# A change to a kernel

A Trainium2 kernel in Tile. Each change is traced through the code before it is run; then its result is given, and at the end why.

## The inputs

From the reference program:

~~~python
kernel_name = 'mk_vit_tower_d2_tok_img256_9cb0e7'
~~~

The reference program's inputs, by name, type and shape:

~~~text
x: float32 [4, 3, 224, 224]
L0_tok_ln1_g: float32 [192]
L0_tok_ln1_b: float32 [192]
L0_tok_W1: float32 [192, 256]
L0_tok_b1: float32 [256]
L0_tok_ln2_g: float32 [256]
L0_tok_ln2_b: float32 [256]
L0_tok_Wp1: float32 [256, 256]
L0_tok_bp1: float32 [256]
L0_tok_lnp_g: float32 [256]
L0_tok_lnp_b: float32 [256]
L0_tok_Wp2: float32 [256, 256]
L0_tok_bp2: float32 [256]
L0_attn_gamma: float32 [256]
L0_attn_beta: float32 [256]
L0_attn_Wq: float32 [256, 256]
L0_attn_Wk: float32 [256, 256]
L0_attn_Wv: float32 [256, 256]
L0_attn_Wg: float32 [256, 256]
L0_attn_bg: float32 [256]
L0_attn_Wo: float32 [256, 256]
L0_attn_bo: float32 [256]
L0_ffn_router_w1: float32 [256, 128]
L0_ffn_router_b1: float32 [128]
L0_ffn_router_w2: float32 [128, 6]
L0_ffn_router_b2: float32 [6]
L0_ffn_expert_w1: float32 [6, 256, 256]
L0_ffn_expert_b1: float32 [6, 256]
L0_ffn_expert_w2: float32 [6, 256, 256]
L0_ffn_expert_b2: float32 [6, 256]
L0_ffn_expert_w3: float32 [6, 256, 256]
L0_ffn_expert_b3: float32 [6, 256]
L1_attn_W_qkv: float32 [256, 768]
L1_attn_b_qkv: float32 [768]
L1_attn_W_out: float32 [256, 256]
L1_attn_b_out: float32 [256]
L1_ffn_sW1: float32 [256, 256]
L1_ffn_sb1: float32 [256]
L1_ffn_sW2: float32 [256, 128]
L1_ffn_sb2: float32 [128]
L1_ffn_sW3: float32 [128, 256]
L1_ffn_sb3: float32 [256]
L1_ffn_eW1: float32 [4, 256, 128]
L1_ffn_eb1: float32 [4, 128]
L1_ffn_eW2: float32 [4, 128, 64]
L1_ffn_eb2: float32 [4, 64]
L1_ffn_eW3: float32 [4, 64, 256]
L1_ffn_eb3: float32 [4, 256]
L1_ffn_gW: float32 [256, 4]
L1_ffn_gb: float32 [4]
~~~

## The kernel

This version passes the check below. Parts that the changes do not touch are left out, as marked.

~~~python
import math
from contextlib import ExitStack
import concourse.bass as bass
import concourse.tile as tile
from concourse import mybir
from concourse.masks import make_identity
from concourse._compat import with_exitstack
F32 = mybir.dt.float32
I32 = mybir.dt.int32
AF = mybir.ActivationFunctionType
ALU = mybir.AluOpType
AX = mybir.AxisListType
P = 128
TT = 112
NI = 4
TPI = 7
NT = NI * TPI
SEQ = TPI * TT
TOK = NI * SEQ
REP = 3
D = 256
PATCH = 8
CH = 3
# ... lines 24 to 26 left out
GT = 4
GN = GT * TT
HALF = SEQ // 2
E0 = 6
E1 = 4
BLK = 256
NBLK = (2 * TOK - E0) // BLK + E0
QMAX = -(-TOK // BLK)
CAP = QMAX * BLK
DUMMY = E0 * CAP
XROWS = DUMMY + BLK
EW = 6 * D + 4
HEADS = 8
CHEAD = D // HEADS
@with_exitstack
def tile_vit_tower(ctx: ExitStack, tc: tile.TileContext, a: dict, out: bass.AP):
    nc = tc.nc
    const = ctx.enter_context(tc.tile_pool(name="const", bufs=1))
    res = ctx.enter_context(tc.tile_pool(name="res", bufs=1))
    small = ctx.enter_context(tc.tile_pool(name="small", bufs=3))
    layer0 = ctx.enter_context(ExitStack())
    wts = layer0.enter_context(tc.tile_pool(name="wts", bufs=1, side="right"))
    psum = ctx.enter_context(tc.tile_pool(name="psum", bufs=7, space=bass.MemoryType.PSUM))
    psum_s = ctx.enter_context(tc.tile_pool(name="psum_s", bufs=1, space=bass.MemoryType.PSUM))
# ... lines 51 to 53 left out
    def copy_out(dst, src):
        turn[0] += 1
        if turn[0] % 2:
            nc.scalar.copy(dst, src)
        else:
            nc.vector.tensor_copy(dst, src)
# ... lines 60 to 67 left out
    eps = const.tile([P, 1], F32, tag="eps", name="eps")
# ... lines 69 to 73 left out
    headmask = const.tile([P, P], F32, tag="headmask", name="headmask")
# ... lines 75 to 78 left out
    rank = {}
    for n in (E0, E1):
        rank[n] = const.tile([P, n], F32, tag=f"rank{n}", name=f"rank{n}")
        for j in range(n):
            nc.vector.memset(rank[n][:, j : j + 1], float(n - j))
    allones = const.tile([TT, TT], F32, tag="allones", name="allones")
    nc.gpsimd.memset(allones, 1.0)
    before = const.tile([TT, TT], F32, tag="before", name="before")
# ... lines 87 to 90 left out
    base0 = const.tile([TT, E0], F32, tag="base0", name="base0")
    for e in range(E0):
        nc.vector.memset(base0[:, e : e + 1], float(CAP * e))
    NQ = QMAX * E0
# ... lines 95 to 109 left out
    pt = ps_tile("ptable")
# ... lines 111 to 113 left out
    rows = {}
    plan = []
    def want(key, src, n, width=P):
        rows[key] = sum(k for _, k, _ in plan)
        plan.append((src, n, width))
    for key, name in (
        ("ln2_g", "L0_tok_ln2_g"), ("ln2_b", "L0_tok_ln2_b"), ("lnp_g", "L0_tok_lnp_g"),
        ("lnp_b", "L0_tok_lnp_b"), ("gamma", "L0_attn_gamma"), ("beta", "L0_attn_beta"),
        ("bg", "L0_attn_bg"), ("router_b1", "L0_ffn_router_b1"), ("sb1", "L1_ffn_sb1"),
        ("sb2", "L1_ffn_sb2"),
    ):
        want(key, a[name].rearrange("(r p) -> r p", p=P), a[name].shape[0] // P)
    want("bv", a["L1_attn_b_qkv"][2 * D : 3 * D].rearrange("(r p) -> r p", p=P), 2)
    want("eb1_0", a["L0_ffn_expert_b1"].rearrange("e (r p) -> (e r) p", p=P), 2 * E0)
    want("eb2_0", a["L0_ffn_expert_b2"].rearrange("e (r p) -> (e r) p", p=P), 2 * E0)
    want("eb1_1", a["L1_ffn_eb1"], E1)
    want("eb2_1", a["L1_ffn_eb2"].rearrange("(r i) k -> r (i k)", i=2), E1 // 2)
    nrows = sum(k for _, k, _ in plan)
    stage = const.tile([nrows, P], F32, tag="stage", name="stage")
    nc.vector.memset(stage, 0.0)
    r0 = 0
    for src, n, width in plan:
        nc.gpsimd.dma_start(out=stage[r0 : r0 + n, :width], in_=src)
        r0 += n
# ... lines 138 to 143 stand in the diff
        nc.gpsimd.dma_start(out=t, in_=src.partition_broadcast(TT))
        return t
    def weight(pool, key, src, p=P, eng=nc.sync):
        k, n = src.shape
        t = pool.tile([p, k // p, n], F32, tag=key, name=key)
        eng.dma_start(out=t, in_=src.rearrange("(c p) n -> p c n", p=p))
# ... lines 150 to 156 stand in the diff
    for b in range(NI):
        for c in range(CH):
            eng = nc.sync if (b * CH + c) % 2 else nc.scalar
            eng.dma_start(
                out=img[b * HP : (b + 1) * HP, c].rearrange("h p w q -> h (p w q)"),
                in_=a["x"][b, c].rearrange("(h p) w -> h (p w)", p=PATCH),
            )
    dram = ctx.enter_context(tc.tile_pool(name="dram", bufs=1, space=bass.MemoryType.DRAM))
    xrows = dram.tile([XROWS, D], F32, tag="xrows", name="xrows")
    yrows = dram.tile([XROWS, D], F32, tag="yrows", name="yrows")
    ln1 = tokp.tile([2, PD], F32, tag="ln1", name="ln1")
    nc.gpsimd.dma_start(out=ln1[:1], in_=a["L0_tok_ln1_g"].unsqueeze(0))
    nc.gpsimd.dma_start(out=ln1[1:], in_=a["L0_tok_ln1_b"].unsqueeze(0))
# ... lines 170 to 174 left out
        nc.sync.dma_start(out=W1[p0 : p0 + f1 - f0, i, :], in_=by_ch[c, s0 : s0 + f1 - f0, :])
    b1 = spread(tokp, "b1", a["L0_tok_b1"])
    Wp1 = weight(tokp, "Wp1", a["L0_tok_Wp1"])
    bp1 = spread(tokp, "bp1", a["L0_tok_bp1"])
    Wp2 = weight(tokp, "Wp2", a["L0_tok_Wp2"])
# ... lines 180 to 200 stand in the diff
        n = min(8, (XROWS - r) // P)
        for rows_ in (xrows, yrows):
            nc.sync.dma_start(
                out=rows_[r : r + n * P, :].rearrange("(p k) d -> p (k d)", k=n),
                in_=nothing[:, : n * D],
            )
    h = res.tile([TT, NT, D], F32, tag="h", name="h")
    wk = res.tile([TT, 2, NT], F32, tag="wk", name="wk")
    pos = res.tile([TT, 2, NT], I32, tag="pos", name="pos")
    def ln_stats(src, n, twice=False):
        st = small.tile([TT, GT, 6], F32, tag="st", name="st")
        mv = small.tile([TT, GT, 2], F32, tag="mv", name="mv")
        for j in range(n):
            nc.vector.bn_stats(st[:, j, :], src(j))
            nc.vector.bn_aggr(mv[:, j, :], st[:, j, :])
# ... lines 216 to 226 left out
    def normalised(src, n, twice=False):
        mv, r = ln_stats(src, n, twice)
        xn = norm[0].tile([TT, GT, D], F32, tag="xn", name="xn")
        for j in range(n):
            nc.vector.tensor_scalar(
                xn[:, j, :], src(j), mv[:, j, 0:1], r[:, j : j + 1], ALU.subtract, ALU.mult
            )
        return xn
    def transposed(xn, n, put):
        for c in range(2):
            pt = ps_tile("pt")
            for j in range(n):
                nc.tensor.transpose(
                    pt[:, j * TT : (j + 1) * TT], xn[:, j, c * P : (c + 1) * P], ident[:TT, :TT]
                )
            put(c, pt[:, : n * TT])
    def mm_t(n, w, wcols, xT, name, chunks=2):
        pm = ps_tile(name)
        for c in range(chunks):
            nc.tensor.matmul(
                pm[: wcols.stop - wcols.start, :n], w[:, c, wcols], xT(c),
                start=(c == 0), stop=(c == chunks - 1),
            )
        return pm[: wcols.stop - wcols.start, :n]
    def mm_rows(tiles, xT, w, name, chunks=2):
        pm = ps_tile(name)[:TT].rearrange("p (t d) -> p t d", t=2)
        for i, t in enumerate(tiles):
            for c in range(chunks):
                nc.tensor.matmul(
                    pm[:, i, :], xT(c, t), w[:, c, :], start=(c == 0), stop=(c == chunks - 1)
                )
        return pm[:, : len(tiles), :]
    def over(vec, n):
        return vec.unsqueeze(1).to_broadcast([TT, n, vec.shape[1]])
    def halves(tiles):
        return [tiles[i : i + 2] for i in range(0, len(tiles), 2)]
    groups = [list(range(g, g + GT)) for g in range(0, NT, GT)]
    def cut(t0, n):
        return slice(t0 * TT, (t0 + n) * TT)
    with tc.tile_pool(name="tokw", bufs=2) as work:
# ... lines 267 to 278 left out
            r = work.tile([TT, GT], F32, tag="pr", name="pr")
# ... lines 280 to 327 left out
        with tc.manual_schedule(engines={mybir.EngineType.DVE, mybir.EngineType.PE}):
# ... lines 329 to 336 left out
                    pc = ps_tile("pc")
# ... lines 338 to 340 left out
        def added(pm_of, dst, bias, stats):
            st = mv = None
            if stats:
                st = small.tile([TT, GT, 6], F32, tag="st", name="st")
                mv = small.tile([TT, GT, 2], F32, tag="mv", name="mv")
            for two in halves(range(GT)):
                pm = pm_of(two)
# ... lines 348 to 357 left out
        def rows_of(y, stats):
            mv, r = stats
            nc.vector.reciprocal(r, r)
            xn = work.tile([TT, GT, D], F32, tag="xn", name="xn")
# ... lines 362 to 367 left out
        def turned_rows(xn, func, g, b):
            xT = work.tile([P, 2, GN], F32, tag=f"xT{g}", name=f"xT{g}")
            def put(c, pt):
                nc.scalar.activation(xT[:, c, :], pt, func, scale=col(g, c), bias=col(b, c))
            transposed(xn, GT, put)
            return xT
        second, third = {}, {}
        for g in range(len(groups) + 2):
# ... lines 376 to 379 left out
            if g < len(groups):
                t0 = groups[g][0]
# ... lines 382 to 386 left out
            if 1 <= g <= len(groups):
                y2 = work.tile([TT, GT, D], F32, tag="y2", name="y2", bufs=1)
                stats2 = added(
                    lambda two: mm_rows(two, lambda c, j: tT[:, c, cut(j, 1)], Wp1, "pwp1"),
                    y2, bp1, True,
                )
            if g < len(groups):
                second[g] = rows_of(y, stats)
            if g >= 2:
                t2 = groups[g - 2][0]
                added(
                    lambda two: mm_rows(two, lambda c, j: sT[:, c, cut(j, 1)], Wp2, "pwp2"),
                    h[:, t2 : t2 + GT, :], bp2, False,
                )
# ... lines 401 to 493 stand in the diff
        def t3(tag, e=E):
            return small.tile([TT, GT, e], F32, tag=f"{tag}{E}", name=tag)[:, :n, :]
        def t2(tag):
            return small.tile([TT, GT], F32, tag=tag, name=tag)[:, :n]
        rk = rank[E][:TT].unsqueeze(1).to_broadcast([TT, n, E])
        m = t2("m")
        nc.vector.tensor_reduce(m, lg, AX.X, ALU.max)
        nc.vector.tensor_tensor(lg, lg, b(m), ALU.subtract)
        p = t3("p")
        nc.scalar.activation(p, lg, AF.Exp)
        z = t2("z")
        nc.vector.tensor_reduce(z, p, AX.X, ALU.add)
        nc.vector.reciprocal(z, z)
        nc.vector.tensor_tensor(p, p, b(z), ALU.mult)
# ... lines 508 to 510 left out
        left = p
        for k in range(2):
            mk = t2(f"mk{k}")
            nc.vector.tensor_reduce(mk, left, AX.X, ALU.max)
            sel = t3(f"sel{k}")
# ... lines 516 to 520 left out
            if k == 0:
                left = t3("left")
                nc.vector.scalar_tensor_tensor(left, sel, -2.0, p, ALU.mult, ALU.add)
        sel = chosen[0]
# ... lines 525 to 527 left out
        nc.vector.reciprocal(z, z)
        w = t3("w", E + 1)
        nc.vector.memset(w[:, :, E : E + 1], 1.0)
        nc.vector.tensor_tensor(w[:, :, :E], ex, b(z), ALU.mult)
        return w
    def weights_t(pool, w, n, E):
        pw = psum_s.tile([P, 512], F32, tag="pss", name="pw")
        for j in range(n):
            nc.tensor.transpose(pw[:E, j * TT : (j + 1) * TT], w[:, j, :E], ident[:TT, :TT])
        wT = pool.tile([8, GN], F32, tag="wT", name="wT")
        nc.vector.tensor_copy(wT[:E, : n * TT], pw[:E, : n * TT])
        return wT[:E]
    def layer_input(pool, t0, n, name):
        xn = normalised(lambda j: h[:, t0 + j, :], n)
# ... lines 542 to 559 stand in the diff
        nc.vector.tensor_reduce(mean, qkw, AX.X, ALU.add)
        nc.vector.tensor_scalar(mean, mean, 1.0 / D, None, ALU.mult)
        nc.vector.tensor_tensor(
            qkw, qkw, mean.unsqueeze(3).to_broadcast([P, 2, 2, D]), ALU.subtract
        )
        qkb = bqkv[:, : 2 * D].rearrange("p (i d) -> p i d", i=2)
        meanb = w1p.tile([TT, 2], F32, tag="meanb", name="meanb")
        nc.vector.tensor_reduce(meanb, qkb, AX.X, ALU.add)
        nc.vector.tensor_scalar(meanb, meanb, 1.0 / D, None, ALU.mult)
        nc.vector.tensor_tensor(
            qkb, qkb, meanb.unsqueeze(2).to_broadcast([TT, 2, D]), ALU.subtract
        )
        WvT = w1p.tile([P, 2, D], F32, tag="WvT", name="WvT")
        pt = ps_tile("pwv").rearrange("p (k i) -> p k i", k=2)
        for k in range(2):
            for c in range(2):
                nc.tensor.transpose(
                    pt[:, k, c * P : (c + 1) * P],
                    Wqkv[:, c, 2 * D + k * P : 2 * D + (k + 1) * P], ident,
                )
        nc.vector.tensor_copy(WvT, pt)
        Wvo = w1p.tile([P, 2, D], F32, tag="Wvo", name="Wvo")
        for c in range(2):
            pw = ps_tile("pwvo")[:, :D]
            for k in range(2):
                nc.tensor.matmul(
                    pw, WvT[:, k, c * P : (c + 1) * P], Wout[:, k, :],
                    start=(k == 0), stop=(k == 1),
                )
            nc.scalar.copy(Wvo[:, c, :], pw)
        bvs = w1p.tile([P, 2, P], F32, tag="bvs", name="bvs")
        for k in range(2):
            nc.vector.tensor_copy(bvs[:, k, :], col("bv", k).to_broadcast([P, P]))
        bvo = w1p.tile([P, D], F32, tag="bvo", name="bvo")
        pw = ps_tile("pbvo")[:, :D]
        for k in range(2):
            nc.tensor.matmul(pw, bvs[:, k, :], Wout[:, k, :], start=(k == 0), stop=(k == 1))
        nc.vector.tensor_copy(bvo, pw)
# ... lines 598 to 735 stand in the diff
        )
        used = small.tile([NQ, 1], F32, tag="used", name="used", bufs=1)
        nc.vector.tensor_tensor(used, pn[:NQ, :1], tcol[:, 0:1], ALU.is_gt)
        pp = psum_s.tile([P, 512], F32, tag="pss", name="pplace")
        nc.tensor.matmul(pp[:NQ, :1], before[:NQ, :NQ], used, start=True, stop=True)
        place = small.tile([NQ, 1], F32, tag="place", name="place", bufs=1)
        nc.vector.tensor_copy(place, pp[:NQ, :1])
        here = small.tile([NQ, NBLK], F32, tag="here", name="here", bufs=1)
        nc.vector.tensor_scalar(here, blk, place, used, ALU.is_equal, ALU.mult)
        pm = psum_s.tile([P, 512], F32, tag="pss", name="pmeta")
        for k in range(3):
            nc.tensor.matmul(
                pm[:1, k * NBLK : (k + 1) * NBLK], tcol[:, k + 1 : k + 2], here,
                start=True, stop=True,
            )
# ... lines 751 to 756 stand in the diff
    eW1 = [weight(fw1, f"eW1_{e}", a["L1_ffn_eW1"][e]) for e in range(E1)]
    eW2 = fw1.tile([P, E1, 64], F32, tag="eW2", name="eW2")
    nc.sync.dma_start(out=eW2, in_=a["L1_ffn_eW2"].rearrange("e k n -> k e n"))
    eW3 = fw1.tile([P, E1 // 2, D], F32, tag="eW3", name="eW3")
    nc.sync.dma_start(out=eW3, in_=a["L1_ffn_eW3"].rearrange("(r i) k n -> (i k) r n", i=2))
    gW = weight(fw1, "gW", a["L1_ffn_gW"])
    gb = spread(fw1, "gb", a["L1_ffn_gb"])
    lastb = fw1.tile([E1 + 1, D], F32, tag="lastb", name="lastb")
    nc.gpsimd.dma_start(out=lastb[:E1], in_=a["L1_ffn_eb3"])
    nc.gpsimd.dma_start(out=lastb[E1 : E1 + 1], in_=a["L1_ffn_sb3"].unsqueeze(0))
    halfsel = fw1.tile([E1, E1 // 2, P], F32, tag="halfsel", name="halfsel")
# ... lines 768 to 775 left out
    lina = linear.enter_context(tc.tile_pool(name="lina", bufs=2, reuse_waits="tile"))
# ... lines 777 to 779 left out
    xTs, qTs, uks, qks, sums, gs, kvos, stats, ys = ({} for _ in range(9))
    def fetch(u):
        if u >= len(units):
            return
        b, j0, n = units[u]
        y = ys[u] = lina.tile([TT, GT, 2, D], F32, tag="ys", name="ys", bufs=3)
        for j in range(n):
            for k in range(2):
                t = b * TPI + j0 + j
                got = nc.gpsimd.indirect_dma_start(
                    out=y[:, j, k, :], out_offset=None, in_=yrows[:, :],
                    in_offset=bass.IndirectOffsetOnAxis(ap=pos[:, k, t : t + 1], axis=0),
                )
                tc.add_to_no_dep_group("fetched", got.ins)
    def stats_one(u, j):
        if u >= len(units) or j >= units[u][2]:
            return
        b, j0, n = units[u]
# ... lines 798 to 803 left out
        if j == 0:
            st = small.tile([TT, GT, 6], F32, tag="st", name="st")
            mv = small.tile([TT, GT, 2], F32, tag="mv", name="mv")
            stats[u] = st, mv
        st, mv = stats[u]
# ... lines 809 to 813 left out
        b, j0, n = units[u]
        t0 = b * TPI + j0
        st, mv = stats.pop(u)
# ... lines 817 to 830 left out
        xT = xTs[u] = lina.tile([P, 2, GN], F32, tag="lxT", name="lxT", bufs=4)
        transposed(xas[u % 4], n, lambda c, pt: copy_out(xT[:, c, : n * TT], pt))
    work = layer0.enter_context(
        tc.tile_pool(name="blocks", bufs=2, side="right", reuse_waits="tile")
# ... lines 835 to 868 left out
        pt = ps_tile("ptb").rearrange("p (c n) -> p c n", c=2)
# ... lines 870 to 874 left out
        xT = inT[i] = work.tile([P, 2, BLK], F32, tag="xTb", name="xTb")
# ... lines 876 to 879 left out
        dst = work.tile([P, 2, BLK], F32, tag=f"hb{k}", name=f"hb{k}")
# ... lines 881 to 896 left out
        pm = ps_tile("pyb").rearrange("p (t d) -> p t d", t=2)
# ... lines 898 to 910 left out
        put = nc.sync.dma_start(
            out=yrows[bass.ds(rowof.pop(i), BLK), :].rearrange("(t p) d -> p t d", p=P), in_=y
        )
        tc.declare_no_dep(put.ins, group="fetched", reason="other rows")
    after = {}
    for u, (b, j0, n) in enumerate(units[:3]):
        last = (b * TPI + j0 + n) * TT
        after[u] = min(NBLK, E0 * -(-last // BLK)) - 1
    assert after[0] < after[1] < after[2] == NBLK - 1
    with tc.manual_schedule(engines={mybir.EngineType.DVE, mybir.EngineType.SP}):
# ... lines 921 to 944 left out
    lin = linear.enter_context(tc.tile_pool(name="lin", bufs=2, reuse_waits="tile"))
    def q_k(u):
        n = units[u][2]
        xT = xTs[u]
        qk = qks[u] = lin.tile([TT, GT, 2 * D], F32, tag="qk", name="qk")
        ss = small.tile([TT, GT, 2], F32, tag="ss", name="ss")
        s4 = small.tile([TT, GT], F32, tag="s4", name="s4")
        junk = lin.tile([TT, D], F32, tag="junk", name="junk", bufs=1)
# ... lines 953 to 970 left out
        b, j0, n = units[u]
# ... lines 972 to 989 left out
        b, j0, n = units[u]
        if j0 == 0:
            acc = sums[b] = lin.tile([TT, 2, D], F32, tag="acc", name="acc")
# ... lines 993 to 1000 left out
        qT = qTs[u] = lin.tile([P, 2, GN], F32, tag="lqT", name="lqT", bufs=3)
        transposed(qks.pop(u), n, lambda c, pt: copy_out(qT[:, c, : n * TT], pt))
    def k_x(b):
        acc = sums.pop(b)
        pn = psum_s.tile([P, 512], F32, tag="pss", name="pn")
# ... lines 1006 to 1029 left out
        pt = ps_tile("pgT").rearrange("p (i c) -> p i c", i=2)
# ... lines 1031 to 1051 left out
        b, j0, n = units[u]
        xT, qT, kvo = xTs.pop(u), qTs.pop(u), kvos[b]
        for two in halves(range(n)):
# ... lines 1055 to 1097 left out
    with tc.tile_pool(name="ffn1", bufs=2) as work:
        norm[0] = work
        nxt = layer_input(work, 0, GT, "xT1")
        for tiles in groups:
            t0 = tiles[0]
            xT = nxt
            pg = psum_s.tile([P, 512], F32, tag="pss", name="pgate")
# ... lines 1105 to 1122 left out
            s2 = work.tile([P, GN], F32, tag="rT", name="s2")
# ... lines 1124 to 1187 left out
~~~

## The check

Each version is built for the chip and then run in the instruction-level simulator with its race detector on. The run must end, and the outputs must be finite and agree with the reference within bounds. A version can fail by a data race, a semaphore race, a deadlock, NaN or inf, wrong values, a read of memory that it has not written, or a refusal by the build. The simulator fills memory that was never written with NaN and refuses most reads of bytes that still belong to an earlier tile. Tile gives a tile its slot at its first write; tiles of one tag take their slots in the order in which the code first writes them, while other ready work may be reordered; a deadlock over slots is found when the kernel is built.

## Change 1, to the kernel above

~~~diff
--- before.py
+++ after.py
@@ -138,6 +138,8 @@
     cols = const.tile([P, nrows], F32, tag="cols", name="cols")
     def col(key, i=0, n=P):
         return cols[:n, rows[key] + i : rows[key] + i + 1]
+    def col2(key):
+        return cols[:, rows[key] : rows[key] + 2]
     def spread(pool, key, src):
         n = src.shape[0]
         t = pool.tile([TT, n], F32, tag=key, name=key)
@@ -150,7 +152,7 @@
         return t
     attention = ctx.enter_context(ExitStack())
     attw = attention.enter_context(tc.tile_pool(name="attw", bufs=1))
-    norm = [attention.enter_context(tc.tile_pool(name="norm", bufs=2))]
+    norm = [None]
     tok = ctx.enter_context(ExitStack())
     tokp = tok.enter_context(tc.tile_pool(name="tok", bufs=1))
     img = tokp.tile([TT, CH, PATCH, HP, PATCH], F32, tag="img", name="img")
@@ -180,21 +182,14 @@
     bp2 = spread(tokp, "bp2", a["L0_tok_bp2"])
     Wk = weight(attw, "Wk", a["L0_attn_Wk"])
     Wv = weight(attw, "Wv", a["L0_attn_Wv"])
+    bo = spread(attw, "bo", a["L0_attn_bo"])
     Wq = weight(attw, "Wq", a["L0_attn_Wq"])
     Wg = weight(attw, "Wg", a["L0_attn_Wg"])
     Wo = weight(attw, "Wo", a["L0_attn_Wo"])
-    bo = spread(attw, "bo", a["L0_attn_bo"])
     rw1 = weight(wts, "rw1", a["L0_ffn_router_w1"])
     rw2 = wts.tile([P, E0], F32, tag="rw2", name="rw2")
     nc.sync.dma_start(out=rw2, in_=a["L0_ffn_router_w2"])
     rb2 = spread(wts, "rb2", a["L0_ffn_router_b2"])
-    ew = wts.tile([P, E0, EW], F32, tag="ew", name="ew")
-    for e in range(E0):
-        for i, name in enumerate(("expert_w1", "expert_w2", "expert_w3")):
-            nc.sync.dma_start(
-                out=ew[:, e, i * 2 * D : (i + 1) * 2 * D].rearrange("p (c n) -> p c n", c=2),
-                in_=a[f"L0_ffn_{name}"][e].rearrange("(c p) n -> p c n", p=P),
-            )
     nothing = tokp.tile([P, 8 * D], F32, tag="nothing", name="nothing")
     nc.gpsimd.memset(nothing, 0.0)
     for r in range(0, XROWS, 8 * P):
@@ -401,93 +396,6 @@
             if 1 <= g <= len(groups):
                 third[g - 1] = rows_of(y2, stats2)
     tok.close()
-    for e in range(E0):
-        for i in (0, 1):
-            b = cols[:, rows[f"eb{i + 1}_0"] + 2 * e :][:, :2]
-            nc.vector.tensor_copy(ew[:, e, 6 * D + 2 * i : 6 * D + 2 * i + 2], b)
-    scale = REP / math.sqrt(CHEAD) / math.sqrt(REP * SEQ)
-    with tc.tile_pool(name="att", bufs=1) as attp:
-        mT = attp.tile([P, 2, TOK], F32, tag="mT", name="mT")
-        kT = attp.tile([P, 2, TOK], F32, tag="kT", name="kT")
-        vT = attp.tile([P, 2, TOK], F32, tag="vT", name="vT")
-        for tiles in groups:
-            t0 = tiles[0]
-            g = cut(t0, GT)
-            xn = normalised(lambda j: h[:, t0 + j, :], GT, twice=True)
-            nc.gpsimd.tensor_tensor(
-                h[:, t0 : t0 + GT, :], h[:, t0 : t0 + GT, :], over(bo, GT), ALU.add
-            )
-            def put(c, pt):
-                nc.vector.tensor_scalar(
-                    mT[:, c, g], pt, col("gamma", c), col("beta", c), ALU.mult, ALU.add
-                )
-            transposed(xn, GT, put)
-            for w, dst in ((Wk, kT), (Wv, vT)):
-                for o in range(2):
-                    copy_out(
-                        dst[:, o, g],
-                        mm_t(GN, w, slice(o * P, (o + 1) * P), lambda c: mT[:, c, g], "pkv"),
-                    )
-        for s in range(NI):
-            sl = slice(s * SEQ, (s + 1) * SEQ)
-            qT = attp.tile([P, 2, SEQ], F32, tag="qT", name="qT", bufs=2)
-            part = small.tile([P, 2, NI], F32, tag="part", name="part")
-            for o in range(2):
-                for i in range(2):
-                    n0 = s * SEQ + i * HALF
-                    pq = mm_t(
-                        HALF, Wq, slice(o * P, (o + 1) * P),
-                        lambda c: mT[:, c, n0 : n0 + HALF], "pq",
-                    )
-                    nc.scalar.copy(qT[:, o, i * HALF : (i + 1) * HALF], pq)
-            for o in range(2):
-                for t in range(NI):
-                    prod = attp.tile([P, SEQ], F32, tag="prod", name="prod", bufs=2)
-                    nc.vector.scalar_tensor_tensor(
-                        prod, qT[:, o, :], 1.0, kT[:, o, t * SEQ : (t + 1) * SEQ],
-                        ALU.mult, ALU.mult, accum_out=part[:, o, t : t + 1],
-                    )
-            pl = psum_s.tile([P, 512], F32, tag="pss", name="pl")
-            nc.tensor.matmul(
-                pl[:, : 2 * NI], headmask, part.rearrange("p o t -> p (o t)"),
-                start=True, stop=True,
-            )
-            plv = pl[:, : 2 * NI].rearrange("p (o t) -> p o t", t=NI)
-            att = small.tile([P, 2, NI], F32, tag="att", name="att")
-            mx = small.tile([P, 2], F32, tag="mx0", name="mx0")
-            nc.vector.tensor_reduce(mx, plv, AX.X, ALU.max)
-            nc.vector.tensor_tensor(
-                att, plv, mx.unsqueeze(2).to_broadcast([P, 2, NI]), ALU.subtract
-            )
-            nc.scalar.activation(att, att, AF.Exp, scale=scale)
-            nc.vector.tensor_reduce(mx, att, AX.X, ALU.add)
-            nc.vector.reciprocal(mx, mx)
-            nc.vector.tensor_tensor(att, att, mx.unsqueeze(2).to_broadcast([P, 2, NI]), ALU.mult)
-            oT = attp.tile([P, 2, SEQ], F32, tag="oT", name="oT", bufs=2)
-            for o in range(2):
-                for i in range(2):
-                    n0 = s * SEQ + i * HALF
-                    pg = mm_t(
-                        HALF, Wg, slice(o * P, (o + 1) * P),
-                        lambda c: mT[:, c, n0 : n0 + HALF], "pg",
-                    )
-                    gate = attp.tile([P, HALF], F32, tag="gate", name="gate", bufs=2)
-                    nc.scalar.activation(gate, pg, AF.Sigmoid, bias=col("bg", o))
-                    acc = oT[:, o, i * HALF : (i + 1) * HALF]
-                    for t in range(NI):
-                        v = vT[:, o, t * SEQ + i * HALF : t * SEQ + (i + 1) * HALF]
-                        if t == 0:
-                            nc.vector.tensor_scalar(acc, v, att[:, o, 0:1], None, ALU.mult)
-                        else:
-                            nc.vector.scalar_tensor_tensor(
-                                acc, v, att[:, o, t : t + 1], acc, ALU.mult, ALU.add
-                            )
-                    nc.vector.tensor_tensor(acc, acc, gate, ALU.mult)
-            for two in halves(range(TPI)):
-                pm = mm_rows(two, lambda c, j: oT[:, c, cut(j, 1)], Wo, "pwo")
-                ht = h[:, s * TPI + two[0] : s * TPI + two[-1] + 1, :]
-                nc.vector.tensor_tensor(ht, pm, ht, ALU.add)
-    attention.close()
     def top2(lg, n, E):
         def b(x):
             return x.unsqueeze(2).to_broadcast([TT, n, E])
@@ -542,18 +450,6 @@
         xT = pool.tile([P, 2, GN], F32, tag="xT", name=name)
         transposed(xn, n, lambda c, pt: copy_out(xT[:, c, : n * TT], pt))
         return xT
-    def add_weighted(pm, two, t0, w, e):
-        for i, j in enumerate(two):
-            ht = h[:, t0 + j, :]
-            nc.vector.scalar_tensor_tensor(
-                ht, pm[:, i, :], w[:, j, e : e + 1], ht, ALU.mult, ALU.add
-            )
-    w1p = ctx.enter_context(tc.tile_pool(name="w1p", bufs=1))
-    fw1 = ctx.enter_context(tc.tile_pool(name="ffn1w", bufs=1))
-    Wqkv = weight(w1p, "Wqkv", a["L1_attn_W_qkv"])
-    bqkv = spread(w1p, "bqkv", a["L1_attn_b_qkv"])
-    Wout = weight(w1p, "Wout", a["L1_attn_W_out"])
-    bout = spread(w1p, "bout", a["L1_attn_b_out"])
     def layer1_weights():
         qkw = Wqkv[:, :, : 2 * D].rearrange("p c (i d) -> p c i d", i=2)
         mean = w1p.tile([P, 2, 2], F32, tag="mean", name="mean")
@@ -598,138 +494,367 @@
         bres = bout
         nc.vector.tensor_tensor(bres, bout, bvo[:TT], ALU.add)
         return Wvo, bvo, bres
+    scale = REP / math.sqrt(CHEAD) / math.sqrt(REP * SEQ)
+    att = attention.enter_context(tc.tile_pool(name="att", bufs=1, reuse_waits="tile"))
+    kT = att.tile([P, 2, TOK], F32, tag="kT", name="kT")
+    mT = att.tile([P, 2, TOK], F32, tag="mT", name="mT")
+    vT = att.tile([P, 2, TOK], F32, tag="vT", name="vT")
+    bgh = small.tile([P, 2], F32, tag="bgh", name="bgh", bufs=1)
+    nc.vector.tensor_scalar(bgh, col2("bg"), 0.5, None, ALU.mult)
+    with tc.tile_pool(name="kv", bufs=2, side="right", reuse_waits="tile") as norm[0]:
+        for tiles in groups:
+            t0 = tiles[0]
+            g = cut(t0, GT)
+            xn = normalised(lambda j: h[:, t0 + j, :], GT, twice=True)
+            def put(c, pt):
+                nc.scalar.activation(
+                    mT[:, c, g], pt, AF.Identity, scale=col("gamma", c), bias=col("beta", c)
+                )
+            transposed(xn, GT, put)
+            for w, dst in ((Wk, kT), (Wv, vT)):
+                for o in range(2):
+                    nc.scalar.copy(
+                        dst[:, o, g],
+                        mm_t(GN, w, slice(o * P, (o + 1) * P), lambda c: mT[:, c, g], "pkv"),
+                    )
+            ht = h[:, t0 : t0 + GT, :]
+            nc.vector.tensor_tensor(ht, ht, over(bo, GT), ALU.add)
+    mid = ExitStack()
+    attr = mid.enter_context(tc.tile_pool(name="attr", bufs=2, side="right", reuse_waits="tile"))
+    route = mid.enter_context(tc.tile_pool(name="route", bufs=1, side="right", reuse_waits="tile"))
+    qTs, gates, atts, oTs, sums, stats0, rows0, turned0, logits0, picked = ({} for _ in range(10))
+    pqs, pgs = {}, {}
+    scatters = []
+    def q_mm(s, o):
+        if s >= NI:
+            return
+        pqs[s, o] = [
+            mm_t(
+                HALF, Wq, slice(o * P, (o + 1) * P),
+                lambda c: mT[:, c, s * SEQ + i * HALF :][:, :HALF], "pq",
+            )
+            for i in range(2)
+        ]
+    def q_copy(s, o):
+        if s >= NI:
+            return
+        if o == 0:
+            qTs[s] = attr.tile([P, 2, SEQ], F32, tag="qT", name="qT")
+        for i, pq in enumerate(pqs.pop((s, o))):
+            nc.scalar.copy(qTs[s][:, o, i * HALF : (i + 1) * HALF], pq)
+    def gate_mm(s, o):
+        pgs[s, o] = [
+            mm_t(
+                HALF, Wg, slice(o * P, (o + 1) * P),
+                lambda c: mT[:, c, s * SEQ + i * HALF :][:, :HALF], "pg",
+            )
+            for i in range(2)
+        ]
+    def gate_act(s, o):
+        gate = gates[s, o] = attr.tile([P, SEQ], F32, tag="gate", name="gate")
+        for i, pg in enumerate(pgs.pop((s, o))):
+            nc.scalar.activation(
+                gate[:, i * HALF : (i + 1) * HALF], pg, AF.Tanh, bias=bgh[:, o : o + 1], scale=0.5
+            )
+    def products(s, o, ts=range(NI)):
+        if s >= NI:
+            return
+        if s not in atts:
+            atts[s] = small.tile([P, 2, NI], F32, tag="part", name="part")
+        for t in ts:
+            prod = attr.tile([P, SEQ], F32, tag="prod", name="prod")
+            nc.vector.scalar_tensor_tensor(
+                prod, qTs[s][:, o, :], 1.0, kT[:, o, t * SEQ : (t + 1) * SEQ],
+                ALU.mult, ALU.mult, accum_out=atts[s][:, o, t : t + 1],
+            )
+    def weights_of_images(s):
+        pl = psum_s.tile([P, 512], F32, tag="pss", name="pl")
+        nc.tensor.matmul(
+            pl[:, : 2 * NI], headmask, atts[s].rearrange("p o t -> p (o t)"),
+            start=True, stop=True,
+        )
+        plv = pl[:, : 2 * NI].rearrange("p (o t) -> p o t", t=NI)
+        w = atts[s] = small.tile([P, 2, NI], F32, tag="att", name="att")
+        mx = small.tile([P, 2], F32, tag="mx0", name="mx0")
+        nc.vector.tensor_reduce(mx, plv, AX.X, ALU.max)
+        nc.vector.tensor_tensor(w, plv, mx.unsqueeze(2).to_broadcast([P, 2, NI]), ALU.subtract)
+        nc.scalar.activation(w, w, AF.Exp, scale=scale)
+        nc.vector.tensor_reduce(mx, w, AX.X, ALU.add)
+        nc.vector.reciprocal(mx, mx)
+        nc.vector.scalar_tensor_tensor(
+            w, w, 0.5, mx.unsqueeze(2).to_broadcast([P, 2, NI]), ALU.mult, ALU.mult
+        )
+    def first_value(s, o, n0, n, eng):
+        if s not in oTs:
+            oTs[s] = attr.tile([P, 2, SEQ], F32, tag="oT", name="oT")
+        acc, v, w = oTs[s][:, o, n0 : n0 + n], vT[:, o, n0 : n0 + n], atts[s][:, o, 0:1]
+        if eng is nc.scalar:
+            nc.scalar.activation(acc, v, AF.Copy, scale=w)
+        else:
+            nc.vector.tensor_scalar(acc, v, w, None, ALU.mult)
+    def values(s, o, n0, n):
+        acc = oTs[s][:, o, n0 : n0 + n]
+        for t in range(1, NI):
+            nc.vector.scalar_tensor_tensor(
+                acc, vT[:, o, t * SEQ + n0 : t * SEQ + n0 + n], atts[s][:, o, t : t + 1], acc,
+                ALU.mult, ALU.add,
+            )
+        nc.vector.scalar_tensor_tensor(
+            acc, gates[s, o][:, n0 : n0 + n], 1.0, acc, ALU.add, ALU.mult
+        )
+    def attended(s, two):
+        if s not in sums:
+            sums[s] = small.tile([TT, TPI], F32, tag="sums", name="sums")
+        pm = mm_rows(two, lambda c, j: oTs[s][:, c, cut(j, 1)], Wo, "pwo")
+        for i, j in enumerate(two):
+            ht = h[:, s * TPI + j, :]
+            nc.vector.scalar_tensor_tensor(
+                ht, pm[:, i, :], 1.0, ht, ALU.mult, ALU.add, accum_out=sums[s][:, j : j + 1]
+            )
+    def squares_of(u):
+        b, j0, n = u
+        nm = small.tile([TT, TPI], F32, tag="nm7", name="nm7")
+        ss = small.tile([TT, TPI], F32, tag="ss7", name="ss7")
+        r = small.tile([TT, TPI], F32, tag="r7", name="r7")
+        nc.vector.tensor_scalar(nm[:, :n], sums[b][:, j0 : j0 + n], -1.0 / D, None, ALU.mult)
+        junk = route.tile([TT, D], F32, tag="junk", name="junk")
+        for j in range(n):
+            nc.scalar.activation(
+                junk, h[:, b * TPI + j0 + j, :], AF.Square, bias=nm[:, j : j + 1],
+                accum_out=ss[:, j : j + 1],
+            )
+        stats0[u] = nm, ss, r
+    def scales_of(u):
+        b, j0, n = u
+        nm, ss, r = stats0[u]
+        nc.scalar.activation(r[:, :n], ss[:, :n], AF.Sqrt, scale=1.0 / D, bias=eps[:TT])
+        nc.vector.reciprocal(r[:, :n], r[:, :n])
+        nc.vector.tensor_tensor(nm[:, :n], nm[:, :n], r[:, :n], ALU.mult)
+    def rows_of_part(u):
+        b, j0, n = u
+        nm, ss, r = stats0.pop(u)
+        if j0 == 0:
+            rows0[b] = route.tile([TT, TPI, D], F32, tag="xn0", name="xn0", bufs=4)
+        for j in range(n):
+            nc.scalar.activation(
+                rows0[b][:, j0 + j, :], h[:, b * TPI + j0 + j, :], AF.Identity,
+                scale=r[:, j : j + 1], bias=nm[:, j : j + 1],
+            )
+    def pieces(u):
+        b, j0, n = u
+        return [(k, min(GT, n - k)) for k in range(0, n, GT)]
+    def turn_part(u):
+        b, j0, n = u
+        xT = turned0[u] = route.tile([P, 2, SEQ], F32, tag="xT0", name="xT0")
+        for k, m in pieces(u):
+            transposed(
+                rows0[b][:, j0 + k : j0 + k + m], m,
+                lambda c, pt: nc.scalar.copy(xT[:, c, cut(k, m)], pt),
+            )
+    def router(u):
+        xT = turned0[u]
+        rT = turned0[u] = route.tile([P, SEQ], F32, tag="rT0", name="rT0")
+        for k, m in pieces(u):
+            nc.scalar.activation(
+                rT[:, cut(k, m)],
+                mm_t(m * TT, rw1, slice(0, P), lambda c: xT[:, c, cut(k, m)], "pr"),
+                AF.Relu, bias=col("router_b1"),
+            )
+    def router_logits(u):
+        b, j0, n = u
+        rT = turned0.pop(u)
+        pr = psum_s.tile([P, 512], F32, tag="pss", name="plg")
+        for j in range(n):
+            nc.tensor.matmul(
+                pr[:TT, j * E0 : (j + 1) * E0], rT[:, cut(j, 1)], rw2, start=True, stop=True
+            )
+        logits0[u] = pr[:TT, : n * E0].rearrange("p (j e) -> p j e", e=E0)
+    running = [None]
+    def choose(u):
+        b, j0, n = u
+        def t7(tag, *shape):
+            return small.tile([TT, *shape], F32, tag=tag, name=tag)
+        def wide(x):
+            return x.unsqueeze(2).to_broadcast([TT, n, E0])
+        rk = rank[E0][:TT].unsqueeze(1).to_broadcast([TT, n, E0])
+        lg = t7("lg7", n, E0)
+        nc.vector.tensor_tensor(lg, logits0.pop(u), over(rb2, n), ALU.add)
+        m = t7("m7", n)
+        nc.vector.tensor_reduce(m, lg, AX.X, ALU.max)
+        nc.vector.tensor_tensor(lg, lg, wide(m), ALU.subtract)
+        p = t7("p7", n, E0)
+        nc.scalar.activation(p, lg, AF.Exp)
+        sel = t7("sel7", 2, n, E0)
+        nc.vector.scalar_tensor_tensor(sel[:, 0], lg, 0.0, rk, ALU.is_equal, ALU.mult)
+        nc.vector.tensor_reduce(m, sel[:, 0], AX.X, ALU.max)
+        nc.vector.tensor_tensor(sel[:, 0], sel[:, 0], wide(m), ALU.is_equal)
+        left = t7("left7", n, E0)
+        nc.vector.scalar_tensor_tensor(left, sel[:, 0], -1e30, lg, ALU.mult, ALU.add)
+        second = t7("second7", n)
+        nc.vector.tensor_reduce(second, left, AX.X, ALU.max)
+        nc.vector.tensor_tensor(sel[:, 1], left, wide(second), ALU.is_equal)
+        nc.vector.tensor_tensor(sel[:, 1], sel[:, 1], rk, ALU.mult)
+        nc.vector.tensor_reduce(m, sel[:, 1], AX.X, ALU.max)
+        nc.vector.tensor_tensor(sel[:, 1], sel[:, 1], wide(m), ALU.is_equal)
+        tiles = t7("tiles7", n + 1, E0)
+        if running[0] is None:
+            nc.vector.memset(tiles[:, 0, :], 0.0)
+        else:
+            nc.vector.tensor_copy(tiles[:, 0, :], running[0])
+        nc.vector.tensor_tensor(tiles[:, 1:, :], sel[:, 0], sel[:, 1], ALU.add)
+        if n == 7:
+            odd = tiles.rearrange("p (k i) e -> p k i e", i=2)
+            nc.vector.tensor_tensor(odd[:, :, 1], odd[:, :, 1], odd[:, :, 0], ALU.add)
+            for k in (0, 4):
+                nc.vector.tensor_tensor(
+                    tiles[:, k + 2 : k + 4], tiles[:, k + 2 : k + 4], over(tiles[:, k + 1], 2),
+                    ALU.add,
+                )
+            nc.vector.tensor_tensor(tiles[:, 4:], tiles[:, 4:], over(tiles[:, 3], 4), ALU.add)
+        else:
+            for j in range(n):
+                nc.vector.tensor_tensor(tiles[:, j + 1], tiles[:, j + 1], tiles[:, j], ALU.add)
+        running[0] = tiles[:, n, :]
+        picked[u] = sel, tiles, p, second
+    def count(u):
+        b, j0, n = u
+        sel, tiles, p, second = picked[u]
+        pc = psum_s.tile([P, 512], F32, tag="pss", name="pcount")
+        out_ = pc[:TT, : n * E0]
+        for k in range(2):
+            nc.tensor.matmul(
+                out_, before, sel[:, k].rearrange("p j e -> p (j e)"), start=(k == 0), stop=False
+            )
+        nc.tensor.matmul(
+            out_, allones, tiles[:, :n, :].rearrange("p j e -> p (j e)"), start=False, stop=True
+        )
+        picked[u] = sel, out_.rearrange("p (j e) -> p j e", e=E0), p, second
+    def send(u):
+        b, j0, n = u
+        t0 = b * TPI + j0
+        sel, before_, p, second = picked[u]
+        at = small.tile([TT, n, E0], F32, tag="at7", name="at7")
+        nc.vector.tensor_tensor(at, before_, over(base0, n), ALU.add)
+        nc.vector.tensor_tensor(
+            sel, sel, at.unsqueeze(1).to_broadcast([TT, 2, n, E0]), ALU.mult
+        )
+        place = small.tile([TT, 2, n], F32, tag="place7", name="place7")
+        nc.vector.tensor_reduce(place, sel, AX.X, ALU.add)
+        nc.vector.tensor_copy(pos[:, :, t0 : t0 + n], place)
+        for j in range(n):
+            for k in range(2):
+                put = nc.gpsimd.indirect_dma_start(
+                    out=xrows[:, :],
+                    out_offset=bass.IndirectOffsetOnAxis(
+                        ap=pos[:, k, t0 + j : t0 + j + 1], axis=0
+                    ),
+                    in_=rows0[b][:, j0 + j, :], in_offset=None,
+                )
+                tc.declare_no_dep(put.ins, group="scatter", reason="distinct rows")
+                tc.add_to_no_dep_group("scatter", put.ins)
+                scatters.append(put.ins.name)
+    def mix(u):
+        b, j0, n = u
+        t0 = b * TPI + j0
+        sel, before_, p, second = picked.pop(u)
+        z = small.tile([TT, n], F32, tag="z7", name="z7")
+        nc.vector.tensor_reduce(z, p, AX.X, ALU.add)
+        nc.vector.reciprocal(z, z)
+        nc.scalar.activation(second, second, AF.Exp)
+        nc.vector.scalar_tensor_tensor(second, second, 1.0, z, ALU.subtract, ALU.mult)
+        nc.scalar.activation(second, second, AF.Exp)
+        first = wk[:, 0, t0 : t0 + n]
+        nc.vector.tensor_scalar(z, second, 1.0, None, ALU.add)
+        nc.vector.reciprocal(first, z)
+        nc.vector.tensor_tensor(wk[:, 1, t0 : t0 + n], second, first, ALU.mult)
+    ENG = mybir.EngineType
+    with tc.manual_schedule(engines={ENG.DVE, ENG.PE, ENG.Activation}):
+        for o in range(2):
+            q_mm(0, o)
+            q_copy(0, o)
+        products(0, 0)
+        for s in range(NI):
+            u = (s - 1, 0, TPI) if s else None
+            last = s == NI - 1
+            gate_mm(s, 0)
+            gate_mm(s, 1)
+            if u:
+                squares_of(u)
+            products(s, 1)
+            gate_act(s, 0)
+            if u:
+                scales_of(u)
+            q_mm(s + 1, 0)
+            weights_of_images(s)
+            cols_ = [(0, GN), (GN, SEQ - GN)] if last else [(0, SEQ)]
+            first_value(s, 0, *cols_[0], nc.vector)
+            first_value(s, 1, *cols_[0], nc.scalar)
+            if u:
+                rows_of_part(u)
+            gate_act(s, 1)
+            q_copy(s + 1, 0)
+            if u:
+                turn_part(u)
+            q_mm(s + 1, 1)
+            if u:
+                router(u)
+            q_copy(s + 1, 1)
+            if u:
+                router_logits(u)
+            for o in range(2):
+                values(s, o, *cols_[0])
+            if u:
+                choose(u)
+            if not last:
+                for k, two in enumerate(halves(range(TPI))):
+                    attended(s, two)
+                    products(s + 1, 0, [k])
+                    if u and k == 0:
+                        count(u)
+                        send(u)
+                if u:
+                    mix(u)
+                continue
+            ua, ub = (s, 0, GT), (s, GT, TPI - GT)
+            for o in range(2):
+                first_value(s, o, *cols_[1], nc.scalar)
+            attended(s, [0, 1])
+            attended(s, [2, 3])
+            count(u)
+            send(u)
+            squares_of(ua)
+            for o in range(2):
+                values(s, o, *cols_[1])
+            scales_of(ua)
+            rows_of_part(ua)
+            attended(s, [4, 5])
+            attended(s, [6])
+    attention.close()
+    w1p = ctx.enter_context(tc.tile_pool(name="w1p", bufs=1, reuse_waits="tile"))
+    Wqkv = weight(w1p, "Wqkv", a["L1_attn_W_qkv"])
+    Wout = weight(w1p, "Wout", a["L1_attn_W_out"])
+    bqkv = spread(w1p, "bqkv", a["L1_attn_b_qkv"])
+    bout = spread(w1p, "bout", a["L1_attn_b_out"])
     meta = w1p.tile([1, 3, NBLK], I32, tag="meta", name="meta")
-    with tc.tile_pool(name="route", bufs=2, reuse_waits="tile") as work:
-        running = None
-        def route_in(b):
-            t0 = b * TPI
-            st = small.tile([TT, TPI, 6], F32, tag="st7", name="st7")
-            mv = small.tile([TT, TPI, 2], F32, tag="mv7", name="mv7")
-            for j in range(TPI):
-                nc.vector.bn_stats(st[:, j, :], h[:, t0 + j, :])
-                nc.vector.bn_aggr(mv[:, j, :], st[:, j, :])
-            r = small.tile([TT, TPI], F32, tag="r7", name="r7")
-            nc.scalar.activation(r, mv[:, :, 1], AF.Sqrt, bias=eps[:TT])
-            nc.vector.reciprocal(r, r)
-            nm = small.tile([TT, TPI], F32, tag="nm7", name="nm7")
-            nc.vector.scalar_tensor_tensor(nm, mv[:, :, 0], -1.0, r, ALU.mult, ALU.mult)
-            xn = work.tile([TT, TPI, D], F32, tag="xn0", name="xn0", bufs=4)
-            for j in range(TPI):
-                nc.scalar.activation(
-                    xn[:, j, :], h[:, t0 + j, :], AF.Identity,
-                    scale=r[:, j : j + 1], bias=nm[:, j : j + 1],
-                )
-            xT = work.tile([P, 2, SEQ], F32, tag="xT0", name="xT0")
-            rT = work.tile([P, SEQ], F32, tag="rT0", name="rT0")
-            for j0, n in ((0, 4), (4, 3)):
-                transposed(
-                    xn[:, j0 : j0 + n], n, lambda c, pt: copy_out(xT[:, c, cut(j0, n)], pt)
-                )
-                nc.scalar.activation(
-                    rT[:, cut(j0, n)],
-                    mm_t(n * TT, rw1, slice(0, P), lambda c: xT[:, c, cut(j0, n)], "pr"),
-                    AF.Relu, bias=col("router_b1"),
-                )
-            pr = psum_s.tile([P, 512], F32, tag="pss", name="plg")
-            for j in range(TPI):
-                nc.tensor.matmul(
-                    pr[:TT, j * E0 : (j + 1) * E0], rT[:, cut(j, 1)], rw2, start=True, stop=True
-                )
-            lg = small.tile([TT, TPI, E0], F32, tag="lg0", name="lg0")
-            nc.vector.tensor_tensor(
-                lg, pr[:TT, : TPI * E0].rearrange("p (j e) -> p j e", e=E0), over(rb2, TPI),
-                ALU.add,
-            )
-            return xn, lg
-        def route_out(b, xn, lg, running):
-            t0 = b * TPI
-            def t7(tag, *shape):
-                return small.tile([TT, *shape], F32, tag=tag, name=tag)
-            def wide(x):
-                return x.unsqueeze(2).to_broadcast([TT, TPI, E0])
-            m = t7("m7", TPI)
-            nc.vector.tensor_reduce(m, lg, AX.X, ALU.max)
-            nc.vector.tensor_tensor(lg, lg, wide(m), ALU.subtract)
-            p = t7("p7", TPI, E0)
-            nc.scalar.activation(p, lg, AF.Exp)
-            nc.vector.tensor_reduce(m, p, AX.X, ALU.add)
-            nc.vector.reciprocal(m, m)
-            nc.vector.tensor_tensor(p, p, wide(m), ALU.mult)
-            top = t7("top7", 2, TPI)
-            sel = t7("sel7", 2, TPI, E0)
-            left = p
-            for k in range(2):
-                nc.vector.tensor_reduce(top[:, k], left, AX.X, ALU.max)
-                nc.vector.tensor_tensor(sel[:, k], left, wide(top[:, k]), ALU.is_equal)
-                nc.vector.tensor_tensor(
-                    sel[:, k], sel[:, k], rank[E0][:TT].unsqueeze(1).to_broadcast([TT, TPI, E0]),
-                    ALU.mult,
-                )
-                nc.vector.tensor_reduce(m, sel[:, k], AX.X, ALU.max)
-                nc.vector.tensor_tensor(sel[:, k], sel[:, k], wide(m), ALU.is_equal)
-                if k == 0:
-                    left = t7("left7", TPI, E0)
-                    nc.vector.scalar_tensor_tensor(
-                        left, sel[:, 0], -2.0, p, ALU.mult, ALU.add
-                    )
-            both = t7("both7", TPI, E0)
-            nc.vector.tensor_tensor(both, sel[:, 0], sel[:, 1], ALU.add)
-            tiles = t7("tiles7", TPI + 1, E0)
-            if running is None:
-                nc.vector.memset(tiles[:, 0, :], 0.0)
-            else:
-                nc.vector.tensor_copy(tiles[:, 0, :], running)
-            for j in range(TPI):
-                nc.vector.tensor_tensor(tiles[:, j + 1, :], tiles[:, j, :], both[:, j, :], ALU.add)
-            pc = psum_s.tile([P, 512], F32, tag="pss", name="pcount")
-            count = pc[:TT, : TPI * E0].rearrange("p (j e) -> p j e", e=E0)
-            nc.tensor.matmul(
-                pc[:TT, : TPI * E0], before, both.rearrange("p j e -> p (j e)"),
-                start=True, stop=False,
-            )
-            nc.tensor.matmul(
-                pc[:TT, : TPI * E0], allones, tiles[:, :TPI, :].rearrange("p j e -> p (j e)"),
-                start=False, stop=True,
-            )
-            at = t7("at7", TPI, E0)
-            nc.vector.tensor_tensor(at, count, over(base0, TPI), ALU.add)
-            nc.vector.tensor_tensor(
-                sel, sel, at.unsqueeze(1).to_broadcast([TT, 2, TPI, E0]), ALU.mult
-            )
-            place = t7("place7", 2, TPI)
-            nc.vector.tensor_reduce(place, sel, AX.X, ALU.add)
-            nc.vector.tensor_copy(pos[:, :, t0 : t0 + TPI], place)
-            for j in range(TPI):
-                for k in range(2):
-                    put = nc.gpsimd.indirect_dma_start(
-                        out=xrows[:, :],
-                        out_offset=bass.IndirectOffsetOnAxis(
-                            ap=pos[:, k, t0 + j : t0 + j + 1], axis=0
-                        ),
-                        in_=xn[:, j, :], in_offset=None,
-                    )
-                    scattered(put)
-            nc.scalar.activation(top, top, AF.Exp)
-            nc.vector.tensor_tensor(m, top[:, 0], top[:, 1], ALU.add)
-            nc.vector.reciprocal(m, m)
-            nc.vector.tensor_tensor(
-                wk[:, :, t0 : t0 + TPI], top, m.unsqueeze(1).to_broadcast([TT, 2, TPI]), ALU.mult
-            )
-            return tiles[:, TPI, :]
-        def scattered(put):
-            tc.declare_no_dep(put.ins, group="scatter", reason="distinct rows")
-            tc.add_to_no_dep_group("scatter", put.ins)
-            scatters.append(put.ins.name)
-        scatters = []
-        parts = {0: route_in(0)}
-        for b in range(NI):
-            if b + 1 < NI:
-                parts[b + 1] = route_in(b + 1)
-            else:
-                Wvo, bvo, bres = layer1_weights()
-            running = route_out(b, *parts.pop(b), running)
+    with tc.manual_schedule(engines={ENG.DVE, ENG.PE, ENG.Activation}):
+        squares_of(ub)
+        turn_part(ua)
+        router(ua)
+        scales_of(ub)
+        rows_of_part(ub)
+        router_logits(ua)
+        choose(ua)
+        count(ua)
+        send(ua)
+        turn_part(ub)
+        router(ub)
+        router_logits(ub)
+        mix(u)
+        choose(ub)
+        count(ub)
+        send(ub)
         often = small.tile([TT, QMAX, E0], F32, tag="often", name="often", bufs=1)
-        nc.vector.tensor_copy(often, running.unsqueeze(1).to_broadcast([TT, QMAX, E0]))
+        nc.vector.tensor_copy(often, running[0].unsqueeze(1).to_broadcast([TT, QMAX, E0]))
         pn = psum_s.tile([P, 512], F32, tag="pss", name="ptotal")
         nc.tensor.matmul(
             pn[:NQ, :1], often.rearrange("p q e -> p (q e)"), ones[:TT], start=True, stop=True
@@ -751,6 +876,22 @@
         nc.vector.tensor_tensor(
             meta, pm[:1, : 3 * NBLK].rearrange("r (k i) -> r k i", k=3), shift, ALU.add
         )
+        Wvo, bvo, bres = layer1_weights()
+    mid.close()
+    ewp = layer0.enter_context(
+        tc.tile_pool(name="ewp", bufs=1, side="right", reuse_waits="tile")
+    )
+    ew = ewp.tile([P, E0, EW], F32, tag="ew", name="ew")
+    for e in range(E0):
+        for i, name in enumerate(("expert_w1", "expert_w2", "expert_w3")):
+            nc.sync.dma_start(
+                out=ew[:, e, i * 2 * D : (i + 1) * 2 * D].rearrange("p (c n) -> p c n", c=2),
+                in_=a[f"L0_ffn_{name}"][e].rearrange("(c p) n -> p c n", p=P),
+            )
+    for i in (0, 1):
+        b = cols[:, rows[f"eb{i + 1}_0"] :][:, : 2 * E0].rearrange("p (e r) -> p e r", r=2)
+        nc.vector.tensor_copy(ew[:, :, 6 * D + 2 * i : 6 * D + 2 * i + 2], b)
+    fw1 = ctx.enter_context(tc.tile_pool(name="ffn1w", bufs=1, reuse_waits="tile"))
     sW1 = weight(fw1, "sW1", a["L1_ffn_sW1"])
     sW2 = weight(fw1, "sW2", a["L1_ffn_sW2"])
     sW3 = weight(fw1, "sW3", a["L1_ffn_sW3"])
~~~

### Trace

1. The hunks in order.
 - `@@138`: `col2` gives a two-column view of `cols`.
 - `@@150`: `norm` starts as `[None]`; the `norm` pool goes.
 - `@@180`: the `bo` load moves up; the `ew` tile and its loads leave `wts`.
 - `@@401`: the old attention block goes: `attp`, the `ew` bias copies, `attention.close()`.
 - `@@542`: `add_weighted` goes; the `w1p` and `fw1` pools and the `w1p` loads move later.
 - `@@598`: new attention. Pools `att` (left), `kv`, `attr`, `route` (right); psum tiles through `mm_t`, `mm_rows`, `transposed`; one-slot `pss`; small tags `sums`, `nm7`, `ss7`, `r7`, `lg7`, `sel7`, `tiles7` and others; two manual schedules. The old `route_out`, which writes `xrows`, `pos` and `wk`, is replaced by `choose`, `count`, `send`, `mix`.
 - `@@751`: `layer1_weights()` moves to the end of the manual schedule; `mid.close()`; `ew` in `ewp`; `fw1` opened.

2. Is `norm[0]` valid at each use? `normalised` calls `norm[0].tile`. The K/V loop runs inside `as norm[0]`, and later `norm[0] = work` stands before `layer_input`. The token phase calls `rows_of`, which takes `xn` from `work`. Closed by those lines.

3. Are the pools closed in stack order? On the left, `tok` closes, `att` opens above `attw`, `attention.close()` ends both, then `w1p` and `fw1` open. On the right, `kv` closes before `attr` and `route`; `mid.close()` precedes `ewp` above `wts`. The order is sound.

4. Space during attention, per partition. `att` is 3 × 2 × 3136 × 4 = 75264. `attr` is 2 × (6272 + 3136 + 3136 + 6272) = 37632. `route` is 1024 + 4 × 7168 + 6272 + 3136 = 39104. `attw` is 5 × 2048 + 1024 = 11264, and `h` is 28672. The sum is 191936. The Trainium skill gives about 208 KiB, 212992 bytes. About 21000 bytes remain for `const`, `small`, `wts`, `wk` and `pos`. Some `const` and `small` tiles are left out, so the total cannot be formed; tiles mostly of at most a few hundred bytes make an overflow unlikely.

5. Can the psum slots lock the manual order? The allocation behind `ps_tile` is left out; the pool has `bufs=7`. In iteration s, PE writes four gate tiles, then two for `q_mm(s + 1, 0)`: six live. ACT frees two in `gate_act(s, 0)`, which needs only PE. The four transposes of `turn_part` come later; ACT reaches `gate_act(s, 1)` and `q_copy(s + 1, 0)` before their copies. Those wait on no later PE work. `q_mm(s + 1, 1)` and `router` hold four tiles, released by Relu and then `q_copy(s + 1, 1)`. The `pwo` tiles are read by DVE pair by pair, with `products(s + 1, 0, [k])` between, whose `qT` half is already copied. No cycle.

6. The single `pss` slot: `pl` is read in `weights_of_images`. `plg` is written in `router_logits` and read by the first add in `choose`; `pcount` comes after it and is read in `send`. The next `pl` follows `send`. In the tail the order is plg(ua), pcount(ua), plg(ub), pcount(ub), `ptotal`, each read before the next is written. Closed.

7. One-slot route tiles: `xT0` of ub is written after `router(ua)` on PE; `rT0` of ub after `router_logits(ua)`. `xn0` has four slots for four images, and `rows0[3]` is made with `j0 == 0` at ua. For `gate`, two slots: `gate_act(s + 1, 0)` waits for `values(s, 0)`, which stands earlier on DVE. Closed.

8. Is the prefix sum in `choose` right for n = 7? `tiles` has eight rows. Pairs give rows 1, 3, 5, 7; k = 0 adds row 1 to rows 2 and 3; k = 4 adds row 5 to rows 6 and 7; the last add puts row 3 onto rows 4 to 7. Each row is the inclusive prefix with row 0 as start. ua has n = 4 and ub n = 3, taken serially. `running[0] = tiles[:, n, :]` is read by the next `choose`, with three slots. `count` uses rows :n, the exclusive counts. Correct.

9. The gate: `Tanh` of half the argument, plus 1, times weights holding the 0.5 factor, equals the sigmoid product. `bgh` is bg × 0.5, matching `scale=0.5`. The row sums come from `accum_out=sums[s][:, j : j + 1]` before `squares_of` reads them; for ua, tiles 0 to 3 are done by `attended(s, [2, 3])`, and for ub after `[6]`. Closed.

10. Who writes `wk` now? The old code wrote `wk[:, :, t0 : t0 + TPI]` in `route_out` for b = 0..3, so all 28 columns. In the new code only `mix` writes it: `first = wk[:, 0, t0 : t0 + n]` and `wk[:, 1, t0 : t0 + n]`. Calls by hand: s = 0 has `u = None`, none. s = 1 calls `mix((0,0,7))`, columns 0 to 6. s = 2 calls `mix((1,0,7))`, columns 7 to 13. s = 3 is last and skips that branch. In the tail `mix(u)` uses the leftover `u = (2,0,7)`, columns 14 to 20.

11. Is there a call for image 3, with ua = (3,0,4) and ub = (3,4,3)? The tail runs `choose(ua)`, `count(ua)`, `send(ua)`, ..., `mix(u)`, `choose(ub)`, `count(ub)`, `send(ub)`, then `often` directly. The hunk ending at old line 735 gives new line 860, and old 751 gives 876, the same offset of 125, so nothing is inserted between. The last hunk adds no `mix`, and the unchanged lines cannot call a function that did not exist. Columns 21 to 27 of `wk`, both k, therefore have no writer in the changed code; `wk = res.tile(...)` is followed in the printed code by no memset.

12. Are those columns used? `fetch` gathers `yrows` rows for t = b * TPI + j0 + j, image 3 among them, and the lines combining them in `stats_one` are left out. `wk` holds the two mixing weights per token and has no other purpose; the passing version filled it for all tiles. `res` is opened once near the start and not reused, so the bytes are never-written NaN, not another tile's.

13. The positions for image 3 are sound: `send(ua)` and `send(ub)` write `pos` columns 21 to 27, so the gather is in bounds. The expert rows are finite, but a multiply by a NaN weight makes `h` of image 3 NaN, and then its output.

14. Ranking. Steps 5 to 7 leave no slot cycle, and step 4 makes a refusal for space unlikely. The certain fault on every schedule is the missing weights of image 3. It is a read of unwritten bytes, but the tile itself is allocated and partly written, so it should show as NaN coming from the combination. The forecast is NaN, with the unwritten-read label as the near alternative.

Verdict before the run: it produces NaN or inf (chance of passing: 4 in 100).

### Result

The version read memory that it had not written, or went out of bounds.

~~~text
RuntimeError: Attempt to read data for sbuf tensor wk_307 (id: 41) accessed memory that's uninitialized
~~~

## Trying a fix

Steps 10 to 12 found it: `wk_307` in the message is the `wk` tile, whose columns 21 to 27 no `mix` call fills. A repair has to supply both missing calls, for `ua` and `ub`, in the tail after each `choose`; `send(ub)` is such a place.

~~~diff
--- before.py
+++ after.py
@@ -854,4 +854,6 @@
         count(ub)
         send(ub)
+        mix(ua)
+        mix(ub)
         often = small.tile([TT, QMAX, E0], F32, tag="often", name="often", bufs=1)
         nc.vector.tensor_copy(often, running[0].unsqueeze(1).to_broadcast([TT, QMAX, E0]))
~~~

`mix(ua)` fills columns 21 to 24 and `mix(ub)` columns 25 to 27, so all 28 are written. Both need only `p` and `second`, which `choose` has already made; `p7`, `second7` and `z7` have three slots each, and no PSUM tile or new tag is added. On DVE and ACT the calls stand after their inputs. The remaining risk is a fault in the later phase that the stop at `wk` hid. Chance of passing: 86 in 100.

The patched version passed the check.

The pass confirms the missing calls as the cause, and no second fault shows; the patched version was not run on a chip. The patch cures the fault and keeps the whole change. Standing before `often`, the two calls put their DVE and ACT work ahead of the block table in the manual order. `mix` pops `picked[u]`, which `count` and `send` read, so each call has to stand after its `send`; by the code, `mix(ua)` could also stand directly after `send(ua)` (not run). The run does not test the two calls separately.

## Why change 1 failed

The rule is the check's own: a version may not read memory that it has not written. Before the change, `route_out` kept it by writing `wk[:, :, t0 : t0 + TPI]` on each of its four calls. A chip would be harmed too: it would weight image 3's expert rows with whatever SBUF held. This is inferred and was not run, since the lines that read `wk` are left out.

The trace in hindsight. The cause was right, but the predicted kind was not: the run ended in a refused uninitialized read, not in NaN. Step 11 decided the cause, with step 10's column count. Step 14 is false in "it should show as NaN coming from the combination": the simulator stopped at the read itself, so step 13's NaN in `h` and the output was not reached either. Step 5 is false in "`gate_act(s, 0)`, which needs only PE": from s = 1 its `gate` slot also waits for `values(s - 1, 0)` on DVE, as step 7 itself says; no cycle follows. Step 12 rested on the left-out reader, step 5 on the left-out `ps_tile`, step 4 on left-out tiles. The patched version's pass settles the doubts of steps 4 to 7 for the build and the simulator.

To carry over. When a loop's last trip is split off and its per-image work moved to a tail, list every output of the old block (here `pos`, `xrows`, `wk`, the running counts and `scatters`) and check that the calls of its writer together cover every part that is read later.
